# A change to a kernel

A Trainium2 kernel in raw Bass. Each change is traced through the code before it is run; then its result is given, and at the end why.

## The inputs

From the reference program:

~~~python
kernel_name = 'mk_prb_d1_jaxref_r8_3b02d2'
~~~

The reference program's inputs, by name, type and shape:

~~~text
L0_attn_hidden_states: float32 [2, 512, 512]
L0_attn_in_proj_w: float32 [18560, 512]
L0_attn_conv_w: float32 [10240, 1, 4]
L0_attn_conv_b: float32 [10240]
L0_attn_dt_bias: float32 [128]
L0_attn_A_log: float32 [128]
L0_attn_D: float32 [128]
L0_attn_norm_weight: float32 [8192]
L0_attn_out_proj_w: float32 [512, 8192]
L0_ffn_W: float32 [512, 512]
L0_ffn_b: float32 [512]
L0_ffn_A: float32 [8, 512, 16]
L0_ffn_B: float32 [8, 16, 512]
L0_ffn_p_scores: float32 [8]
~~~

## The kernel

This version passes the check below. Parts that the changes do not touch are left out, as marked.

~~~python
from contextlib import ExitStack
import concourse.bass as bass
from concourse import mybir
F32 = mybir.dt.float32
F32R = mybir.dt.float32r
BF16 = mybir.dt.bfloat16
ALU = mybir.AluOpType
ACT = mybir.ActivationFunctionType
AX_X = mybir.AxisListType.X
P = 128
BATCH = 2
SEQ = 512
T = BATCH * SEQ
HID = 512
KT = HID // P
HEADS = 128
HD = 64
NS = 128
G = 8
INTER = HEADS * HD
TAPS = 4
CH = 128
NC = SEQ // CH
TC = T // CH
TILES = INTER // P
RG = 8
KG = TILES // RG
EXPERTS, RANK = 8, 16
LN_EPS = 1e-5
RMS_EPS = 1e-5
FFN_EPS = 1e-6
CLAMP = 0.5
MASKED = -1e38
BODY = 4
ROUNDS = TILES // BODY
PAR_B, PAR_C = TILES, TILES + G
W_BIAS, W_D = TAPS, TAPS + 1
CREDIT = 2
# ... lines 39 to 42 left out
def layer_kernel(nc, x, w_pairs, w_dt, params, dt_bias, a_log, norm_w, w_out,
                 f_w, f_b, f_a, f_bm, f_p, out):
    pieces_dram = nc.dram_tensor("cs_pieces", [HEADS, 3, T], BF16, kind="Internal").ap()
    gated_dram = nc.dram_tensor("gated", [TILES, P, T], F32, kind="Internal").ap()
    ffn_dram = nc.dram_tensor("x_plus_ffn", [T, HID], F32, kind="Internal").ap()
    with ExitStack() as top:
        sems = ExitStack()
        top.enter_context(sems)
        def sem(name):
            return sems.enter_context(nc.semaphore(name))
        def alloc(stack):
            def sb(name, shape, dt=F32):
                return stack.enter_context(nc.sbuf_tensor(name, shape, dt))
            def pb(name, shape, dt=F32):
                return stack.enter_context(nc.psum_tensor(name, shape, dt))
            return sb, pb
        ffn_stored = sem("ffn_stored")
        gated_stored = [sem(f"gated_stored{b}") for b in range(BATCH)]
        with ExitStack() as front:
            sb, _ = alloc(front)
            ident = sb("ident", [P, P])
            x_hi = sb("x_hi", [P, KT, T], F32R)
            x_lo = sb("x_lo", [P, KT, T], F32R)
            par = sb("par", [P, TILES + 2 * G, 8])
            dt = sb("dt", [P, TC, HEADS])
# ... lines 68 to 90 left out
            with ExitStack() as one:
# ... lines 92 to 94 left out
                stats = sb("stats", [P, TC, 6])
                mv = sb("mv", [P, TC, 2])
                ln = sb("ln", [P, 4, TC])
                tri = sb("tri", [P, P])
                after = sb("after", [P, P])
                ones = sb("ones", [P, P])
                wd = sb("wd", [P, KT, HEADS])
# ... lines 102 to 343 left out
                    last.then_inc(whole_full, 1)
                bb.close()
            sb, pb = alloc(front)
            cb = sb("cb", [P, TC, G, CH])
            b_tok = sb("b_tok", [P, BATCH, NC - 1, G, NS])
            c_ch = sb("c_ch", [P, G, BATCH, NC - 1, CH])
            proj_bank = pb("proj_bank", [P, 2, SEQ])
            def tap_first(act, dst, b, now, done):
                act.activation(dst, proj_bank[:, b], ACT.Identity, scale=now[:, TAPS - 1:TAPS],
                               bias=now[:, W_BIAS:W_BIAS + 1]).then_inc(done, 1)
            def taps_rest(dve, dst, b, now, taps, before):
                for back in range(1, TAPS):
                    if back > 1:
                        dve.wait_ge(taps, before + back - 1)
                    dve.scalar_tensor_tensor(dst[:, back:], proj_bank[:, b, 0:SEQ - back],
                                             now[:, TAPS - 1 - back:TAPS - back], dst[:, back:],
                                             ALU.mult, ALU.add).then_inc(taps, 1)
            with ExitStack() as two:
# ... lines 362 to 370 left out
                def rounds(eng, one_group):
                    with eng.Fori(0, G // 2 - 1) as r:
                        for k in range(2):
                            one_group(r * 2 + k, k)
                    for k in range(2):
                        one_group(G - 2 + k, k)
                @block.sync
                def _(sp):
                    rounds(sp, lambda g, k: load_pair(sp, g + 2))
# ... lines 380 to 441 left out
                def _(dve):
# ... lines 443 to 448 left out
                    def keep(g, k):
                        for b in range(BATCH):
                            dve.wait_ge(turned, g * 2 + b + 1)
                            dve.tensor_scalar(b_tok[:, b, :, bass.ds(g, 1), :].rearrange("p c g n -> p c (g n)"),
                                              turn_bank[:, b, 0:(NC - 1) * CH].rearrange("p (c n) -> p c n", n=NS),
                                              1.0, None, ALU.mult).then_inc(turned_read, 1)
                        dve.wait_ge(cb_full, g + 1)
                        dve.tensor_scalar(cb[:, :, bass.ds(g, 1), :].rearrange("p c g n -> p c (g n)"),
                                          cb_bank[:].rearrange("p b (c n) -> p (b c) n", n=CH),
                                          1.0, None, ALU.mult).then_inc(cb_read, 1)
                    def both(g, k):
                        one(g + 1, 1 - k)
                        keep(g, k)
# ... lines 462 to 468 left out
                def _(pool):
                    def take(g, k):
                        for z in range(2):
                            pool.tensor_copy(par_now[:, k, z], par[:, bass.ds((PAR_B if z else PAR_C) + g, 1)].rearrange("p a w -> p (a w)")).then_inc(par_ready, 1)
                    take(0, 0)
                    take(1, 1)
                    def one(g, k):
                        split_lo(pool, g + 2, k)
                        if not isinstance(g, int) or g + 2 < G:
                            pool.wait_ge(taps, (g * 4 + 4) * (TAPS - 1))
                            take(g + 2, k)
                        pool.wait_ge(act_done, g * 4 + 2)
                        pool.tensor_copy(c_ch[:, bass.ds(g, 1)].rearrange("p g b c l -> p (g b) (c l)"),
                                         bc[:, k, 0].rearrange("p (b t) -> p b t", b=BATCH)[:, :, CH:]).then_inc(c_kept, 1)
                    rounds(pool, one)
                bb.close()
            with ExitStack() as three:
                sb, pb = alloc(three)
                hs = sb("hs", [P, 2, BATCH, SEQ])
                gate = sb("gate", [P, 2, BATCH, SEQ])
                xd = sb("xd", [P, BATCH, NC, P])
                xw = sb("xw", [P, BATCH, NC - 1, P])
                em = sb("em", [P, BATCH, NC, 2, CH])
                y = sb("y", [P, BATCH, NC, P])
                yg = sb("yg", [P, BATCH, SEQ])
                prev = sb("prev", [P, BATCH, NC - 1, P])
                seg_s = sb("seg_s", [P, 2, T], BF16)
                seg_l = sb("seg_l", [P, 2, 2, T], BF16)
                upper = sb("upper", [P, NC * CH], BF16)
                ident16 = sb("ident16", [P, P], BF16)
                par_now = sb("par_now3", [P, BODY, 8])
                seg_bank = pb("seg_bank", [P, NC, 2, CH])
                turn_bank = pb("turn_bank3", [P, NC, CH])
                diag_bank = pb("diag_bank", [P, NC, P])
                off_bank = pb("off_bank", [P, NC, P])
                state_bank = pb("state_bank", [P, NC, P])
                names = ("tap0", "taps", "hs_ready", "gate_ready", "filled", "hs_turned", "xd_ready", "xw_ready",
                         "seg_full", "exp_done", "m_ready", "states_full", "prev0", "prev_steps", "diag_full",
                         "off_full", "off_scaled", "y_ready", "y_turned", "skip_added", "gated")
                s = {n: sem("b3_" + n) for n in names}
                seg_loaded = [sem(f"seg_loaded{i}") for i in range(2)]
                consts, gate_filled, par_ready = sem("consts3"), sem("b3_gate_filled"), sem("par_ready3")
                STEPS = {"taps": TAPS - 1, "prev_steps": 4}
                def at(name, u):
                    return (u + (1 + CREDIT)) * STEPS.get(name, 1)
                def lend(eng, *owned):
                    for n in owned:
                        eng.sem_inc(s[n], CREDIT * STEPS.get(n, 1))
                def rounds(eng, tile):
                    with eng.Fori(0, ROUNDS - 1) as r:
                        for q in range(BODY):
                            tile(r * BODY + q, q, True, True)
                    for q in range(BODY):
                        t = TILES - BODY + q
                        tile(t, q, t + 1 < TILES, t + 2 < TILES)
# ... lines 524 to 526 left out
                block = bb.enter_context(nc.Block())
                @block.sync
                def _(sp):
                    sp.wait_ge(consts, 6)
                    for b in range(BATCH):
                        sp.sem_inc(gated_stored[b], 16)
                    def segments(t, slot):
                        rows = pieces_dram[bass.ds(t * 2, 2)]
                        sp.dma_start(seg_s[0:6, slot], rows.rearrange("h j n -> (h j) n")).then_inc(seg_loaded[slot], 16)
                        sp.dma_start(seg_l[6:9, slot], rows.rearrange("h j n -> j h n")).then_inc(seg_loaded[slot], 16)
                    segments(0, 0)
                    def tile(t, q, more, more2):
                        if more2:
                            load_pair(sp, t + (G + 2))
                        if more:
                            sp.wait_ge(s["seg_full"], at("seg_full", t * 2 - 1))
                            segments(t + 1, (q + 1) % 2)
                        for b in range(BATCH):
                            sp.wait_ge(s["gated"], at("gated", t * 2 + b))
                            sp.dma_start(gated_dram[bass.ds(t, 1), :, bass.ts(b, SEQ)].rearrange("a p n -> (a p) n"),
                                         yg[:, b]).then_inc(gated_stored[b], 16)
                    rounds(sp, tile)
                    for b in range(BATCH):
                        sp.wait_ge(gated_stored[b], 16 * (TILES + 1))
                @block.tensor
                def _(pe):
                    lend(pe, "filled", "hs_turned", "seg_full", "states_full", "diag_full", "off_full", "y_turned")
                    def fill(t, slot, z, b, part=None):
                        if part != 1:
                            if z == 0 and b == 0:
                                pe.wait_ge(ring["lo"], t + (G + 1))
                            if z == 0:
                                pe.wait_ge(s["gate_ready"], at("gate_ready", t * 2 + (b - 2)))
                            else:
                                pe.wait_ge(s["taps"], at("taps", t * 2 + b))
                        toks = slice(b * SEQ, (b + 1) * SEQ)
                        ks = range(KT) if part is None else range(part * KT // 2, (part + 1) * KT // 2)
                        for k in ks:
                            last = mm3(pe, proj_bank[:, b], w_hi[:, slot, z, k], w_lo[:, slot, z, k],
                                       x_hi[:, k, toks], x_lo[:, k, toks], k == 0, k == KT - 1)
                        if part != 0:
                            last.then_inc(s["filled"] if z == 0 else gate_filled, 1)
                    def turn_hs(t, q, b):
                        u = t * 2 + b
                        pe.wait_ge(s["hs_ready"], at("hs_ready", u))
                        pe.wait_ge(s["skip_added"], at("skip_added", u - 1))
                        for c in range(NC):
                            last = pe.transpose(turn_bank[:, c], hs[:, q % 2, b, bass.ts(c, CH)], ident[:])
                        last.then_inc(s["hs_turned"], 1)
                    def segs(t, q, b):
                        u = t * 2 + b
                        if b == 0:
                            pe.wait_ge(seg_loaded[q % 2], (t + (2 - q % 2)) * 16)
                        pe.wait_ge(s["exp_done"], at("exp_done", u - 1))
                        for c in range(NC):
                            if c % 2 == 0:
                                pe.matmul(seg_bank[:, c:c + 2], ident16[:], upper[:], start=True, stop=False)
                            last = pe.matmul(seg_bank[:, c], seg_s[:, q % 2, bass.ts(NC * b + c, CH)],
                                             seg_l[:, q % 2, :, bass.ts(NC * b + c, CH)], start=False, stop=c % 2 == 1)
                        last.then_inc(s["seg_full"], 1)
                    def states(t, q, b):
                        u = t * 2 + b
                        pe.wait_ge(s["xw_ready"], at("xw_ready", u))
                        pe.wait_ge(s["prev_steps"], at("prev_steps", u - 1))
                        for h in range(2):
                            for c in range(NC - 1):
                                last = pe.matmul(state_bank[:, c, bass.ts(h, HD)], b_tok[:, b, c, 2 * q + h],
                                                 xw[:, b, c, bass.ts(h, HD)], start=True, stop=True)
                        last.then_inc(s["states_full"], 1)
                    def diag(t, q, b):
                        u = t * 2 + b
                        pe.wait_ge(s["m_ready"], at("m_ready", u))
                        pe.wait_ge(s["xd_ready"], at("xd_ready", u))
                        pe.wait_ge(s["y_ready"], at("y_ready", u - 1))
                        for c in range(NC):
                            for h in range(2):
                                last = pe.matmul(diag_bank[:, c, bass.ts(h, HD)], em[:, b, c, h],
                                                 xd[:, b, c, bass.ts(h, HD)], start=True, stop=True)
                        last.then_inc(s["diag_full"], 1)
                    def off(t, q, b):
                        u = t * 2 + b
                        pe.wait_ge(s["prev_steps"], at("prev_steps", u))
                        pe.wait_ge(s["off_scaled"], at("off_scaled", u - 1))
                        for h in range(2):
                            for c in range(NC - 1):
                                last = pe.matmul(off_bank[:, c, bass.ts(h, HD)], c_ch[:, 2 * q + h, b, c],
                                                 prev[:, b, c, bass.ts(h, HD)], start=True, stop=True)
                        last.then_inc(s["off_full"], 1)
                    def turn_y(t, q, b):
                        u = t * 2 + b
                        pe.wait_ge(s["y_ready"], at("y_ready", u))
                        pe.wait_ge(s["xd_ready"], at("xd_ready", t * 2 + 1))
                        for c in range(NC):
                            last = pe.transpose(turn_bank[:, c], y[:, b, c], ident[:])
                        last.then_inc(s["y_turned"], 1)
                    pe.wait_ge(consts, 6)
                    for z in range(2):
                        for b in range(BATCH):
                            fill(0, 0, z, b)
                    def tile(t, q, more, more2):
                        slot = (q + 1) % 2
                        turn_hs(t, q, 0)
                        segs(t, q, 0)
                        if more:
                            fill(t + 1, slot, 0, 0)
                        turn_hs_second(t, q)
                        segs(t, q, 1)
                        states(t, q, 0)
                        diag(t, q, 0)
                        if more:
                            fill(t + 1, slot, 0, 1)
                        off(t, q, 0)
                        if more:
                            fill(t + 1, slot, 1, 0)
                        turn_y(t, q, 0)
                        states(t, q, 1)
                        diag(t, q, 1)
                        if more:
                            fill(t + 1, slot, 1, 1, 0)
                        off(t, q, 1)
                        if more:
                            fill(t + 1, slot, 1, 1, 1)
                        pe.wait_ge(s["skip_added"], at("skip_added", t * 2))
                        turn_y(t, q, 1)
                    def turn_hs_second(t, q):
                        u = t * 2 + 1
                        pe.wait_ge(s["hs_ready"], at("hs_ready", u))
                        pe.wait_ge(s["xd_ready"], at("xd_ready", u - 1))
                        for c in range(NC):
                            last = pe.transpose(turn_bank[:, c], hs[:, q % 2, 1, bass.ts(c, CH)], ident[:])
                        last.then_inc(s["hs_turned"], 1)
                    rounds(pe, tile)
                @block.scalar
                def _(act):
                    lend(act, "tap0", "hs_ready", "gate_ready", "exp_done", "prev0")
                    def silu_hs(t, par_t, b):
                        u = t * 2 + b
                        act.wait_ge(s["taps"], at("taps", u))
                        act.activation(hs[:, par_t, b], hs[:, par_t, b], ACT.Silu).then_inc(s["hs_ready"], 1)
                    def exps(t, b):
                        u = t * 2 + b
                        act.wait_ge(s["seg_full"], at("seg_full", u))
                        act.wait_ge(s["diag_full"], at("diag_full", u - 2))
                        act.activation(em[:, b], seg_bank[:], ACT.Exp).then_inc(s["exp_done"], 1)
                    def first_state(t, b):
                        u = t * 2 + b
                        act.wait_ge(s["states_full"], at("states_full", u))
                        act.wait_ge(s["off_full"], at("off_full", u - 2))
                        act.activation(prev[:, b, 0], state_bank[:, 0], ACT.Copy).then_inc(s["prev0"], 1)
                    for b in range(BATCH):
                        act.wait_ge(s["filled"], at("filled", b))
                        act.wait_ge(par_ready, 1)
                        tap_first(act, hs[:, 0, b], b, par_now[:, 0], s["tap0"])
                    for b in range(BATCH):
                        silu_hs(0, 0, b)
                    for b in range(BATCH):
                        act.wait_ge(gate_filled, b + 1)
                        act.activation(gate[:, 0, b], proj_bank[:, b], ACT.Silu).then_inc(s["gate_ready"], 1)
                    def tile(t, q, more, more2):
                        nxt = (q + 1) % 2
                        exps(t, 0)
                        if more2:
                            act.wait_ge(gate_filled, t * 2 + 2)
                            split_hi(act, t + (G + 2), q % 2)
                        if more:
                            tap_next(t, q, 0)
                        exps(t, 1)
                        first_state(t, 0)
                        if more:
                            tap_next(t, q, 1)
                            silu_hs(t + 1, nxt, 0)
                            silu_hs(t + 1, nxt, 1)
                            silu_gate_next(t, nxt, 0)
                        first_state(t, 1)
                        if more:
                            silu_gate_next(t, nxt, 1)
                    def tap_next(t, q, b):
                        u = t * 2 + 2 + b
                        act.wait_ge(s["filled"], at("filled", u))
                        act.wait_ge(s["skip_added"], at("skip_added", t * 2 - 2 + b))
                        act.wait_ge(par_ready, t + 2)
                        tap_first(act, hs[:, (q + 1) % 2, b], b, par_now[:, (q + 1) % BODY], s["tap0"])
                    def silu_gate_next(t, nxt, b):
                        act.wait_ge(gate_filled, t * 2 + (3 + b))
                        act.wait_ge(s["gated"], at("gated", t * 2 - 2 + b))
                        act.activation(gate[:, nxt, b], proj_bank[:, b], ACT.Silu).then_inc(s["gate_ready"], 1)
                    rounds(act, tile)
                @block.vector
                def _(dve):
                    lend(dve, "taps", "xd_ready", "m_ready", "prev_steps", "off_scaled", "y_ready", "skip_added")
                    def conv(t, q, b):
                        u = t * 2 + b
                        dve.wait_ge(s["tap0"], at("tap0", u))
                        taps_rest(dve, hs[:, q % 2, b], b, par_now[:, q % BODY], s["taps"], at("taps", u - 1))
                    def scale_hs(t, b):
                        u = t * 2 + b
                        dve.wait_ge(s["hs_turned"], at("hs_turned", u))
                        dve.wait_ge(s["diag_full"], at("diag_full", u - 2))
                        dve.wait_ge(s["xw_ready"], at("xw_ready", u - 2))
                        dve.tensor_tensor(by_head(xd[:, b]), by_head(turn_bank[:]),
                                          head(dt[:, NC * b:NC * (b + 1)], t).to_broadcast([P, NC, 2, HD]),
                                          ALU.mult).then_inc(s["xd_ready"], 1)
                    def mix(t, q, b):
                        u = t * 2 + b
                        dve.wait_ge(s["exp_done"], at("exp_done", u))
                        dve.tensor_tensor(em[:, b], em[:, b], cb[:, NC * b:NC * (b + 1), 2 * q:2 * q + 2],
                                          ALU.mult).then_inc(s["m_ready"], 1)
                    def carry(t, b):
                        u = t * 2 + b
                        dve.wait_ge(s["prev0"], at("prev0", u))
                        for c in range(1, NC - 1):
                            if c > 1:
                                dve.wait_ge(s["prev_steps"], at("prev_steps", u - 1) + 2 * (c - 1))
                            for h in range(2):
                                d = bass.ts(h, HD)
                                e = whole[:, b, c - 1, bass.ds(t * 2 + h, 1)]
                                dve.scalar_tensor_tensor(prev[:, b, c, d], prev[:, b, c - 1, d], e,
                                                         state_bank[:, c, d], ALU.mult, ALU.add).then_inc(s["prev_steps"], 1)
                    def join(t, b):
                        u = t * 2 + b
                        dve.wait_ge(s["off_full"], at("off_full", u))
                        dve.wait_ge(s["y_turned"], at("y_turned", u - 2))
                        dve.tensor_tensor(by_head(y[:, b, 1:]), by_head(off_bank[:, 0:NC - 1]),
                                          head(from_start[:, b], t).to_broadcast([P, NC - 1, 2, HD]),
                                          ALU.mult).then_inc(s["off_scaled"], 1)
                        dve.tensor_copy(y[:, b, 0], diag_bank[:, 0])
                        dve.wait_ge(s["off_scaled"], at("off_scaled", u))
                        dve.tensor_tensor(y[:, b, 1:], y[:, b, 1:], diag_bank[:, 1:], ALU.add).then_inc(s["y_ready"], 1)
                    def skip(t, q, b):
                        u = t * 2 + b
                        dve.wait_ge(s["y_turned"], at("y_turned", u))
                        dve.wait_ge(gated_stored[b], (t + 1) * 16)
                        dve.scalar_tensor_tensor(yg[:, b], hs[:, q % 2, b],
                                                 par_now[:, q, W_D:W_D + 1],
                                                 turn_bank[:].rearrange("p c l -> p (c l)"),
                                                 ALU.mult, ALU.add).then_inc(s["skip_added"], 1)
                    for b in range(BATCH):
                        conv(0, 0, b)
                    def tile(t, q, more, more2):
                        scale_hs(t, 0)
                        mix(t, q, 0)
                        if more:
                            conv(t + 1, q + 1, 0)
                        scale_hs(t, 1)
                        mix(t, q, 1)
                        carry(t, 0)
                        if more:
                            conv(t + 1, q + 1, 1)
                        join(t, 0)
                        skip(t, q, 0)
                        carry(t, 1)
                        join(t, 1)
                        skip(t, q, 1)
                    rounds(dve, tile)
                @block.gpsimd
                def _(pool):
                    pool.memset(seg_s[:], 0.0).then_inc(consts, 1)
                    pool.memset(seg_l[:], 0.0).then_inc(consts, 1)
                    pool.memset(upper[:], 0.0).then_inc(consts, 1)
                    pool.wait_ge(consts, 3)
                    pool.affine_select(out=upper[:].rearrange("p (c l) -> p c l", l=CH), in_=upper[:].rearrange("p (c l) -> p c l", l=CH),
                                       compare_op=ALU.is_ge, fill=MASKED, base=0, pattern=[[0, NC], [1, CH]], channel_multiplier=-1)
                    pool.tensor_copy(ident16[:], ident[:])
                    pool.memset(seg_s[0:9], 1.0)
                    pool.memset(seg_l[0:6, :, 1], -1.0)
                    pool.memset(seg_l[0:3, :, 0], -1.0).then_inc(consts, 1)
                    pool.wait_ge(consts, 4)
                    pool.memset(seg_l[0:3, :, 1], 0.0).then_inc(consts, 1)
                    pool.drain().then_inc(consts, 1)
                    lend(pool, "xw_ready", "gated")
                    def decay(t, b):
                        u = t * 2 + b
                        pool.wait_ge(s["xd_ready"], at("xd_ready", u))
                        pool.wait_ge(s["states_full"], at("states_full", u - 2))
                        pool.tensor_tensor(by_head(xw[:, b]), by_head(xd[:, b, 0:NC - 1]),
                                           head(to_end[:, b], t).to_broadcast([P, NC - 1, 2, HD]),
                                           ALU.mult).then_inc(s["xw_ready"], 1)
                    def gating(t, q, b):
                        u = t * 2 + b
                        pool.wait_ge(s["skip_added"], at("skip_added", u))
                        pool.wait_ge(s["gate_ready"], at("gate_ready", u))
                        pool.tensor_tensor(yg[:, b], yg[:, b], gate[:, q % 2, b], ALU.mult).then_inc(s["gated"], 1)
                    def take(t, q):
                        pool.tensor_copy(par_now[:, q % BODY], par[:, bass.ds(t, 1)].rearrange("p a w -> p (a w)")).then_inc(par_ready, 1)
                    take(0, 0)
                    take(1, 1)
                    def tile(t, q, more, more2):
                        if more2:
                            take(t + 2, q + 2)
                        decay(t, 0)
                        decay(t, 1)
                        if more2:
                            split_lo(pool, t + (G + 2), q % 2)
                        gating(t, q, 0)
                        gating(t, q, 1)
                    rounds(pool, tile)
                bb.close()
        with ExitStack() as four:
            sb, pb = alloc(four)
            OB, GB = 4, 4
# ... lines 827 to 844 left out
            LEND = 16
# ... lines 846 to 857 left out
            def _(sp):
                sp.dma_start(nw[:], norm_w).then_inc(acc_loaded, 16)
                sp.dma_start(acc[:], ffn_dram.rearrange("(c p) d -> p c d", p=P)).then_inc(acc_loaded, 16)
                def group(j, k):
                    sp.wait_ge(s4["o_lo"], at4(j * KG - 1))
                    sp.dma_start(o_raw[:], w_out[bass.ds(j, 1)].rearrange("a p k n -> (a p) k n")).then_inc(o_loaded, 16)
                    for b in range(BATCH):
                        sp.wait_ge(s4["lo"], at4(j * TC + (NC * b - NC - 1)))
                        sp.wait_ge(s4["sq"], at4(j * TC + (NC * b - NC - 1)))
                        sp.dma_start(g_raw[:, b], gated_dram[bass.ds(j * KG, KG), :, bass.ts(b, SEQ)].rearrange("k p n -> p k n")).then_inc(g_loaded[b], 16)
                groups(sp, group)
                for c in range(TC):
                    sp.wait_ge(s4["added"], at4((RG - 1) * TC + c))
                    sp.dma_start(out.rearrange("(c p) d -> p c d", p=P)[:, c], acc[:, c]).then_inc(out_stored, 16)
                sp.wait_ge(out_stored, 16 * TC)
# ... lines 873 to 944 left out
            def _(pe):
                lend4(pe, "sum_full", "out_full")
                pe.wait_ge(ready4, 1)
                def group(j, k):
                    pe.wait_ge(s4["o_lo"], at4(j * KG + (KG - 1)))
                    for c in range(TC):
                        n = j * TC + c
                        pe.wait_ge(s4["lo"], at4(n))
                        pe.wait_ge(s4["added"], at4(n - OB))
                        for i in range(KG):
                            last = mm3(pe, out_bank[:, c % OB], g_hi[:, c % GB, i], g_lo[:, c % GB, i],
                                       o_hi[:, k, i], o_lo[:, k, i], i == 0, i == KG - 1)
                        last.then_inc(s4["out_full"], 1)
                        pe.wait_ge(s4["red"], at4(n))
                        pe.wait_ge(s4["ms"], at4(n - 2))
                        pe.matmul(sum_bank[:, c % 2, 0:2], g_red[:, c % 2], one_col[:], start=True, stop=True).then_inc(s4["sum_full"], 1)
                groups(pe, group)
            bb.close()
def kernel(L0_attn_hidden_states, L0_attn_in_proj_w, L0_attn_conv_w, L0_attn_conv_b, L0_attn_dt_bias, L0_attn_A_log,
# ... lines 964 to 967 left out
    c = np.ascontiguousarray
    x = np.asarray(L0_attn_hidden_states).reshape(T, HID)
    w = np.asarray(L0_attn_in_proj_w)
    tiles = w[:INTER * 2 + 2 * G * NS].reshape(-1, P, KT, P).transpose(0, 3, 2, 1)
    gate_t, hs_t = tiles[:TILES], tiles[TILES:2 * TILES]
    b_t, c_t = tiles[2 * TILES:2 * TILES + G], tiles[2 * TILES + G:]
    pairs = np.concatenate([np.stack([c_t, b_t], axis=2), np.stack([hs_t, gate_t], axis=2)])
    w_dt = w[INTER * 2 + 2 * G * NS:].reshape(HEADS, KT, P).transpose(2, 1, 0)
    params = np.zeros((P, TILES + 2 * G, 8), w.dtype)
    params[:, :, :TAPS] = np.asarray(L0_attn_conv_w).reshape(-1, P, TAPS).transpose(1, 0, 2)
    params[:, :, W_BIAS] = np.asarray(L0_attn_conv_b).reshape(-1, P).T
    params[:, :TILES, W_D] = np.repeat(np.asarray(L0_attn_D), HD).reshape(TILES, P).T
    w_out = np.asarray(L0_attn_out_proj_w).reshape(HID, RG, KG, P).transpose(1, 3, 2, 0)
    arrays = {
        "x": x,
        "w_pairs": pairs,
        "w_dt": w_dt,
        "params": params,
        "dt_bias": np.asarray(L0_attn_dt_bias),
        "a_log": np.asarray(L0_attn_A_log),
        "norm_w": np.asarray(L0_attn_norm_weight).reshape(TILES, P).T,
        "w_out": w_out,
        "f_w": np.asarray(L0_ffn_W).reshape(HID, KT, P).transpose(2, 1, 0),
        "f_b": np.asarray(L0_ffn_b),
# ... lines 992 to 997 left out
    args = [nc.dram_tensor(k, v.shape, mybir.dt.from_np(v.dtype), kind="ExternalInput").ap() for k, v in arrays.items()]
    out = nc.dram_tensor("out", (T, HID), F32, kind="ExternalOutput").ap()
# ... lines 1000 to 1003 left out
~~~

## The check

Each version is built for the chip and then run in the instruction-level simulator with its race detector on. The run must end, and the outputs must be finite and agree with the reference within bounds. A version can fail by a data race, a semaphore race, a deadlock, NaN or inf, wrong values, a read of memory that it has not written, or a refusal by the build. The simulator fills memory that was never written with NaN and refuses most reads of bytes that still belong to an earlier tile.

## Change 1, to the kernel above

~~~diff
--- before.py
+++ after.py
@@ -30,8 +30,7 @@
 RMS_EPS = 1e-5
 FFN_EPS = 1e-6
 CLAMP = 0.5
-MASKED = -1e38
-BODY = 4
+BODY = G
 ROUNDS = TILES // BODY
 PAR_B, PAR_C = TILES, TILES + G
 W_BIAS, W_D = TAPS, TAPS + 1
@@ -61,6 +60,7 @@
         with ExitStack() as front:
             sb, _ = alloc(front)
             ident = sb("ident", [P, P])
+            tri = sb("tri", [P, P])
             x_hi = sb("x_hi", [P, KT, T], F32R)
             x_lo = sb("x_lo", [P, KT, T], F32R)
             par = sb("par", [P, TILES + 2 * G, 8])
@@ -95,7 +95,6 @@
                 stats = sb("stats", [P, TC, 6])
                 mv = sb("mv", [P, TC, 2])
                 ln = sb("ln", [P, 4, TC])
-                tri = sb("tri", [P, P])
                 after = sb("after", [P, P])
                 ones = sb("ones", [P, P])
                 wd = sb("wd", [P, KT, HEADS])
@@ -453,9 +452,10 @@
                                               turn_bank[:, b, 0:(NC - 1) * CH].rearrange("p (c n) -> p c n", n=NS),
                                               1.0, None, ALU.mult).then_inc(turned_read, 1)
                         dve.wait_ge(cb_full, g + 1)
-                        dve.tensor_scalar(cb[:, :, bass.ds(g, 1), :].rearrange("p c g n -> p c (g n)"),
+                        dve.tensor_tensor(cb[:, :, bass.ds(g, 1), :].rearrange("p c g n -> p c (g n)"),
                                           cb_bank[:].rearrange("p b (c n) -> p (b c) n", n=CH),
-                                          1.0, None, ALU.mult).then_inc(cb_read, 1)
+                                          tri[:].rearrange("p (c l) -> p c l", c=1).to_broadcast([P, TC, CH]),
+                                          ALU.mult).then_inc(cb_read, 1)
                     def both(g, k):
                         one(g + 1, 1 - k)
                         keep(g, k)
@@ -483,6 +483,7 @@
                     rounds(pool, one)
                 bb.close()
             with ExitStack() as three:
+                PAR = 4
                 sb, pb = alloc(three)
                 hs = sb("hs", [P, 2, BATCH, SEQ])
                 gate = sb("gate", [P, 2, BATCH, SEQ])
@@ -494,9 +495,7 @@
                 prev = sb("prev", [P, BATCH, NC - 1, P])
                 seg_s = sb("seg_s", [P, 2, T], BF16)
                 seg_l = sb("seg_l", [P, 2, 2, T], BF16)
-                upper = sb("upper", [P, NC * CH], BF16)
-                ident16 = sb("ident16", [P, P], BF16)
-                par_now = sb("par_now3", [P, BODY, 8])
+                par_now = sb("par_now3", [P, PAR, 8])
                 seg_bank = pb("seg_bank", [P, NC, 2, CH])
                 turn_bank = pb("turn_bank3", [P, NC, CH])
                 diag_bank = pb("diag_bank", [P, NC, P])
@@ -527,7 +526,7 @@
                 block = bb.enter_context(nc.Block())
                 @block.sync
                 def _(sp):
-                    sp.wait_ge(consts, 6)
+                    sp.wait_ge(consts, 5)
                     for b in range(BATCH):
                         sp.sem_inc(gated_stored[b], 16)
                     def segments(t, slot):
@@ -551,8 +550,8 @@
                 @block.tensor
                 def _(pe):
                     lend(pe, "filled", "hs_turned", "seg_full", "states_full", "diag_full", "off_full", "y_turned")
-                    def fill(t, slot, z, b, part=None):
-                        if part != 1:
+                    def fill(t, slot, z, b, ks=range(KT)):
+                        if ks[0] == 0:
                             if z == 0 and b == 0:
                                 pe.wait_ge(ring["lo"], t + (G + 1))
                             if z == 0:
@@ -560,16 +559,15 @@
                             else:
                                 pe.wait_ge(s["taps"], at("taps", t * 2 + b))
                         toks = slice(b * SEQ, (b + 1) * SEQ)
-                        ks = range(KT) if part is None else range(part * KT // 2, (part + 1) * KT // 2)
                         for k in ks:
                             last = mm3(pe, proj_bank[:, b], w_hi[:, slot, z, k], w_lo[:, slot, z, k],
                                        x_hi[:, k, toks], x_lo[:, k, toks], k == 0, k == KT - 1)
-                        if part != 0:
+                        if ks[-1] == KT - 1:
                             last.then_inc(s["filled"] if z == 0 else gate_filled, 1)
                     def turn_hs(t, q, b):
                         u = t * 2 + b
                         pe.wait_ge(s["hs_ready"], at("hs_ready", u))
-                        pe.wait_ge(s["skip_added"], at("skip_added", u - 1))
+                        pe.wait_ge(s["xd_ready"], at("xd_ready", u - 1))
                         for c in range(NC):
                             last = pe.transpose(turn_bank[:, c], hs[:, q % 2, b, bass.ts(c, CH)], ident[:])
                         last.then_inc(s["hs_turned"], 1)
@@ -579,19 +577,15 @@
                             pe.wait_ge(seg_loaded[q % 2], (t + (2 - q % 2)) * 16)
                         pe.wait_ge(s["exp_done"], at("exp_done", u - 1))
                         for c in range(NC):
-                            if c % 2 == 0:
-                                pe.matmul(seg_bank[:, c:c + 2], ident16[:], upper[:], start=True, stop=False)
                             last = pe.matmul(seg_bank[:, c], seg_s[:, q % 2, bass.ts(NC * b + c, CH)],
-                                             seg_l[:, q % 2, :, bass.ts(NC * b + c, CH)], start=False, stop=c % 2 == 1)
+                                             seg_l[:, q % 2, :, bass.ts(NC * b + c, CH)], start=True, stop=True)
                         last.then_inc(s["seg_full"], 1)
                     def states(t, q, b):
                         u = t * 2 + b
                         pe.wait_ge(s["xw_ready"], at("xw_ready", u))
                         pe.wait_ge(s["prev_steps"], at("prev_steps", u - 1))
-                        for h in range(2):
-                            for c in range(NC - 1):
-                                last = pe.matmul(state_bank[:, c, bass.ts(h, HD)], b_tok[:, b, c, 2 * q + h],
-                                                 xw[:, b, c, bass.ts(h, HD)], start=True, stop=True)
+                        for c in range(NC - 1):
+                            last = pe.matmul(state_bank[:, c], b_tok[:, b, c, q], xw[:, b, c], start=True, stop=True)
                         last.then_inc(s["states_full"], 1)
                     def diag(t, q, b):
                         u = t * 2 + b
@@ -606,20 +600,17 @@
                     def off(t, q, b):
                         u = t * 2 + b
                         pe.wait_ge(s["prev_steps"], at("prev_steps", u))
-                        pe.wait_ge(s["off_scaled"], at("off_scaled", u - 1))
-                        for h in range(2):
-                            for c in range(NC - 1):
-                                last = pe.matmul(off_bank[:, c, bass.ts(h, HD)], c_ch[:, 2 * q + h, b, c],
-                                                 prev[:, b, c, bass.ts(h, HD)], start=True, stop=True)
+                        pe.wait_ge(s["skip_added"], at("skip_added", u - 1))
+                        for c in range(NC - 1):
+                            last = pe.matmul(off_bank[:, c], c_ch[:, q, b, c], prev[:, b, c], start=True, stop=True)
                         last.then_inc(s["off_full"], 1)
                     def turn_y(t, q, b):
                         u = t * 2 + b
                         pe.wait_ge(s["y_ready"], at("y_ready", u))
-                        pe.wait_ge(s["xd_ready"], at("xd_ready", t * 2 + 1))
                         for c in range(NC):
-                            last = pe.transpose(turn_bank[:, c], y[:, b, c], ident[:])
+                            last = pe.transpose(off_bank[:, c], y[:, b, c], ident[:])
                         last.then_inc(s["y_turned"], 1)
-                    pe.wait_ge(consts, 6)
+                    pe.wait_ge(consts, 5)
                     for z in range(2):
                         for b in range(BATCH):
                             fill(0, 0, z, b)
@@ -629,7 +620,7 @@
                         segs(t, q, 0)
                         if more:
                             fill(t + 1, slot, 0, 0)
-                        turn_hs_second(t, q)
+                        turn_hs(t, q, 1)
                         segs(t, q, 1)
                         states(t, q, 0)
                         diag(t, q, 0)
@@ -642,19 +633,11 @@
                         states(t, q, 1)
                         diag(t, q, 1)
                         if more:
-                            fill(t + 1, slot, 1, 1, 0)
+                            fill(t + 1, slot, 1, 1, range(1))
                         off(t, q, 1)
                         if more:
-                            fill(t + 1, slot, 1, 1, 1)
-                        pe.wait_ge(s["skip_added"], at("skip_added", t * 2))
+                            fill(t + 1, slot, 1, 1, range(1, KT))
                         turn_y(t, q, 1)
-                    def turn_hs_second(t, q):
-                        u = t * 2 + 1
-                        pe.wait_ge(s["hs_ready"], at("hs_ready", u))
-                        pe.wait_ge(s["xd_ready"], at("xd_ready", u - 1))
-                        for c in range(NC):
-                            last = pe.transpose(turn_bank[:, c], hs[:, q % 2, 1, bass.ts(c, CH)], ident[:])
-                        last.then_inc(s["hs_turned"], 1)
                     rounds(pe, tile)
                 @block.scalar
                 def _(act):
@@ -685,27 +668,27 @@
                     def tile(t, q, more, more2):
                         nxt = (q + 1) % 2
                         exps(t, 0)
+                        if more:
+                            tap_next(t, q, 0)
+                        exps(t, 1)
+                        first_state(t, 0)
                         if more2:
                             act.wait_ge(gate_filled, t * 2 + 2)
                             split_hi(act, t + (G + 2), q % 2)
                         if more:
-                            tap_next(t, q, 0)
-                        exps(t, 1)
-                        first_state(t, 0)
-                        if more:
                             tap_next(t, q, 1)
                             silu_hs(t + 1, nxt, 0)
-                            silu_hs(t + 1, nxt, 1)
                             silu_gate_next(t, nxt, 0)
                         first_state(t, 1)
                         if more:
+                            silu_hs(t + 1, nxt, 1)
                             silu_gate_next(t, nxt, 1)
                     def tap_next(t, q, b):
                         u = t * 2 + 2 + b
                         act.wait_ge(s["filled"], at("filled", u))
                         act.wait_ge(s["skip_added"], at("skip_added", t * 2 - 2 + b))
                         act.wait_ge(par_ready, t + 2)
-                        tap_first(act, hs[:, (q + 1) % 2, b], b, par_now[:, (q + 1) % BODY], s["tap0"])
+                        tap_first(act, hs[:, (q + 1) % 2, b], b, par_now[:, (q + 1) % PAR], s["tap0"])
                     def silu_gate_next(t, nxt, b):
                         act.wait_ge(gate_filled, t * 2 + (3 + b))
                         act.wait_ge(s["gated"], at("gated", t * 2 - 2 + b))
@@ -717,7 +700,7 @@
                     def conv(t, q, b):
                         u = t * 2 + b
                         dve.wait_ge(s["tap0"], at("tap0", u))
-                        taps_rest(dve, hs[:, q % 2, b], b, par_now[:, q % BODY], s["taps"], at("taps", u - 1))
+                        taps_rest(dve, hs[:, q % 2, b], b, par_now[:, q % PAR], s["taps"], at("taps", u - 1))
                     def scale_hs(t, b):
                         u = t * 2 + b
                         dve.wait_ge(s["hs_turned"], at("hs_turned", u))
@@ -729,8 +712,9 @@
                     def mix(t, q, b):
                         u = t * 2 + b
                         dve.wait_ge(s["exp_done"], at("exp_done", u))
-                        dve.tensor_tensor(em[:, b], em[:, b], cb[:, NC * b:NC * (b + 1), 2 * q:2 * q + 2],
-                                          ALU.mult).then_inc(s["m_ready"], 1)
+                        dve.scalar_tensor_tensor(em[:, b], em[:, b], 1.0,
+                                                 cb[:, NC * b:NC * (b + 1), q:q + 1].to_broadcast([P, NC, 2, CH]),
+                                                 ALU.min, ALU.mult).then_inc(s["m_ready"], 1)
                     def carry(t, b):
                         u = t * 2 + b
                         dve.wait_ge(s["prev0"], at("prev0", u))
@@ -757,22 +741,22 @@
                         dve.wait_ge(s["y_turned"], at("y_turned", u))
                         dve.wait_ge(gated_stored[b], (t + 1) * 16)
                         dve.scalar_tensor_tensor(yg[:, b], hs[:, q % 2, b],
-                                                 par_now[:, q, W_D:W_D + 1],
-                                                 turn_bank[:].rearrange("p c l -> p (c l)"),
+                                                 par_now[:, q % PAR, W_D:W_D + 1],
+                                                 off_bank[:].rearrange("p c l -> p (c l)"),
                                                  ALU.mult, ALU.add).then_inc(s["skip_added"], 1)
                     for b in range(BATCH):
                         conv(0, 0, b)
                     def tile(t, q, more, more2):
                         scale_hs(t, 0)
                         mix(t, q, 0)
+                        scale_hs(t, 1)
                         if more:
                             conv(t + 1, q + 1, 0)
-                        scale_hs(t, 1)
                         mix(t, q, 1)
                         carry(t, 0)
+                        join(t, 0)
                         if more:
                             conv(t + 1, q + 1, 1)
-                        join(t, 0)
                         skip(t, q, 0)
                         carry(t, 1)
                         join(t, 1)
@@ -782,15 +766,11 @@
                 def _(pool):
                     pool.memset(seg_s[:], 0.0).then_inc(consts, 1)
                     pool.memset(seg_l[:], 0.0).then_inc(consts, 1)
-                    pool.memset(upper[:], 0.0).then_inc(consts, 1)
-                    pool.wait_ge(consts, 3)
-                    pool.affine_select(out=upper[:].rearrange("p (c l) -> p c l", l=CH), in_=upper[:].rearrange("p (c l) -> p c l", l=CH),
-                                       compare_op=ALU.is_ge, fill=MASKED, base=0, pattern=[[0, NC], [1, CH]], channel_multiplier=-1)
-                    pool.tensor_copy(ident16[:], ident[:])
+                    pool.wait_ge(consts, 2)
                     pool.memset(seg_s[0:9], 1.0)
                     pool.memset(seg_l[0:6, :, 1], -1.0)
                     pool.memset(seg_l[0:3, :, 0], -1.0).then_inc(consts, 1)
-                    pool.wait_ge(consts, 4)
+                    pool.wait_ge(consts, 3)
                     pool.memset(seg_l[0:3, :, 1], 0.0).then_inc(consts, 1)
                     pool.drain().then_inc(consts, 1)
                     lend(pool, "xw_ready", "gated")
@@ -807,7 +787,7 @@
                         pool.wait_ge(s["gate_ready"], at("gate_ready", u))
                         pool.tensor_tensor(yg[:, b], yg[:, b], gate[:, q % 2, b], ALU.mult).then_inc(s["gated"], 1)
                     def take(t, q):
-                        pool.tensor_copy(par_now[:, q % BODY], par[:, bass.ds(t, 1)].rearrange("p a w -> p (a w)")).then_inc(par_ready, 1)
+                        pool.tensor_copy(par_now[:, q % PAR], par[:, bass.ds(t, 1)].rearrange("p a w -> p (a w)")).then_inc(par_ready, 1)
                     take(0, 0)
                     take(1, 1)
                     def tile(t, q, more, more2):
@@ -968,24 +948,32 @@
     c = np.ascontiguousarray
     x = np.asarray(L0_attn_hidden_states).reshape(T, HID)
     w = np.asarray(L0_attn_in_proj_w)
-    tiles = w[:INTER * 2 + 2 * G * NS].reshape(-1, P, KT, P).transpose(0, 3, 2, 1)
-    gate_t, hs_t = tiles[:TILES], tiles[TILES:2 * TILES]
-    b_t, c_t = tiles[2 * TILES:2 * TILES + G], tiles[2 * TILES + G:]
+    def paired(a, width):
+        return a.reshape(RG, 2, G, width, -1).transpose(0, 2, 1, 3, 4).reshape(a.shape)
+    def tiled(a):
+        return a.reshape(-1, P, KT, P).transpose(0, 3, 2, 1)
+    conv_dim = INTER + 2 * G * NS
+    gate_w, conv_w, dt_w = w[:INTER], w[INTER:INTER + conv_dim], w[INTER + conv_dim:]
+    hs_t, gate_t = tiled(paired(conv_w[:INTER], HD)), tiled(paired(gate_w, HD))
+    b_t, c_t = tiled(conv_w[INTER:INTER + G * NS]), tiled(conv_w[INTER + G * NS:])
     pairs = np.concatenate([np.stack([c_t, b_t], axis=2), np.stack([hs_t, gate_t], axis=2)])
-    w_dt = w[INTER * 2 + 2 * G * NS:].reshape(HEADS, KT, P).transpose(2, 1, 0)
-    params = np.zeros((P, TILES + 2 * G, 8), w.dtype)
-    params[:, :, :TAPS] = np.asarray(L0_attn_conv_w).reshape(-1, P, TAPS).transpose(1, 0, 2)
-    params[:, :, W_BIAS] = np.asarray(L0_attn_conv_b).reshape(-1, P).T
-    params[:, :TILES, W_D] = np.repeat(np.asarray(L0_attn_D), HD).reshape(TILES, P).T
-    w_out = np.asarray(L0_attn_out_proj_w).reshape(HID, RG, KG, P).transpose(1, 3, 2, 0)
+    w_dt = paired(dt_w, 1).reshape(HEADS, KT, P).transpose(2, 1, 0)
+    table = np.zeros((conv_dim, 8), w.dtype)
+    table[:, :TAPS] = np.asarray(L0_attn_conv_w).reshape(conv_dim, TAPS)
+    table[:, W_BIAS] = np.asarray(L0_attn_conv_b)
+    table[:INTER, W_D] = np.repeat(np.asarray(L0_attn_D), HD)
+    table[:INTER] = paired(table[:INTER], HD)
+    params = table.reshape(-1, P, 8).transpose(1, 0, 2)
+    norm_w = paired(np.asarray(L0_attn_norm_weight), HD).reshape(TILES, P).T
+    w_out = paired(np.asarray(L0_attn_out_proj_w).T, HD).reshape(RG, KG, P, HID).transpose(0, 2, 1, 3)
     arrays = {
         "x": x,
         "w_pairs": pairs,
         "w_dt": w_dt,
         "params": params,
-        "dt_bias": np.asarray(L0_attn_dt_bias),
-        "a_log": np.asarray(L0_attn_A_log),
-        "norm_w": np.asarray(L0_attn_norm_weight).reshape(TILES, P).T,
+        "dt_bias": paired(np.asarray(L0_attn_dt_bias), 1),
+        "a_log": paired(np.asarray(L0_attn_A_log), 1),
+        "norm_w": norm_w,
         "w_out": w_out,
         "f_w": np.asarray(L0_ffn_W).reshape(HID, KT, P).transpose(2, 1, 0),
         "f_b": np.asarray(L0_ffn_b),
~~~

### Trace

1. Hunks in order.
 - Constants: `MASKED` goes, `BODY = G` (8, so `ROUNDS` = 8).
 - `tri` moves from `one` to `front`.
 - `keep`: the `cb` evacuation becomes `tensor_tensor` with `tri`.
 - Phase three: `PAR = 4`; `upper` and `ident16` go; `par_now3` has `PAR` slots.
 - `consts` waits 6→5.
 - `fill` takes `ks`; `turn_hs` waits `xd_ready`.
 - `segs` uses start and stop on every matmul; `states` and `off` use 128-wide matmuls with group `q`.
 - `off` waits `skip_added`; `turn_y` writes `off_bank`; `turn_hs_second` goes.
 - ACT: `split_hi` and `silu_hs(t+1, nxt, 1)` move later.
 - DVE: `mix` becomes `scalar_tensor_tensor` min/mult; `scale_hs(t,1)` and `join(t,0)` move earlier; `skip` reads `off_bank`.
 - Pool: constants shorter, `take` modulo `PAR`.
 - Host: `paired` permutes heads.

2. Host permutation. `reshape(RG, 2, G, width, -1).transpose(0, 2, 1, 3, 4)` puts original head 16·rg + 8·h + g at tile t = 8·rg + g, half h. The old code used group `2 * q + h` with q = t mod 4, which is head mod 8. The new head mod 8 is g = t mod 8 = q for both halves. Tile 0 holds heads 0 and 8, tile 13 holds 21 and 29, tile 63 holds 119 and 127. Groups 0, 5 and 7 match `b_tok[:, b, c, q]`.

3. Is every head-indexed array permuted? hs and gate weights, `dt_w`, the hs part of `table` with W_D, `norm_w`, `w_out`, `dt_bias` and `a_log` are. `w_out` becomes (RG, P, KG, HID), the old shape. B and C rows of `table` stay in place from row 8192 = tile 64 = `PAR_B`. The permutation stays inside one rg of 16 heads, so the tiles in each output group keep their set. Sizes divide: 8192/(8·2·8·64) = 1, 128/(8·2·8·1) = 1. Consistent.

4. Mask. The old `affine_select` kept l − p ≥ 0. Now `cb` is multiplied by `tri`, whose fill lies in left-out lines; a prefix-sum stationary operand with ones at k ≤ m would be the same triangle, but the printed lines do not show it. `tri` sits in `front`, so its bytes are not reused by phases two or three, and `bb.close()` precedes phase two. Legality: `cb_bank` is the only PSUM input, `tri` is in SBUF, shapes [P, 8, 128]. Allowed.

5. Without masking, `Exp` sees positive sums and may give inf. The `ALU.min` with 1.0 comes first, so inf becomes 1, then multiplies a `cb` that is 0 there. On the kept side the exponent is at most about 0, so min alters only rounding. inf × 0 does not occur. An inf does sit in `em` briefly; no printed check rejects it.

6. New `mix` operand. in1 is `cb[:, .., q:q+1].to_broadcast([P, NC, 2, CH])`: steps 1024, 0, 1 with counts 4, 2, 128, which cannot merge to two free dimensions. The Trainium skill's page on DVE scalar operands says that the layout with three 3-D patterns has no immediate. Is a three-dimensional in1 with immediate 1.0 refused? The input and output `em[:, b]` are contiguous and could merge. The layout of `scalar_tensor_tensor` itself is not stated, and the other printed uses have fewer dimensions. This remains open as a build risk.

7. `segs`. Each `seg_bank[:, c]` is 256 fp32, two per bank. The second start clears bits, not data, by the skill's PSUM page, and the first group is already finished. Results for c = 0 and 1 survive. `states` and `off` write disjoint 128-column parts of one bank, each a closed group.

8. Banks. `turn_bank` is now read only by `scale_hs`, so `turn_hs(u)` waiting `xd_ready` u−1 covers it; for u = 0, `at` gives 2, which `lend` supplies. `off_bank`: `off(u)` writes, `join` reads, `turn_y(u)` writes after `y_ready`, `skip` reads after `y_turned`, and `off(u+1)` waits `skip_added` at u. Every conflict is ordered. `diag_bank` is read before `y_ready`, which `diag(u+1)` awaits.

9. Constants on Pool: incs 1, 2 from the memsets, wait 2; 3 from `seg_l[0:3, :, 0]`, wait 3; 4, then the drain gives 5. Waiters ask 5. The overlapping `seg_l[0:6, :, 1]` rows lie on partitions 0–15, one core's share, and precede the incrementing memset. Counts agree.

10. `par_now` slots. `take(t+2)` writes slot (t+2) mod 4, last used by t−2; the preceding `gating(t-1)` waited `skip_added` of t−1, after `skip(t-2)`. `skip` uses `q % PAR`; q = 7 reads slot 3, t = 7 likewise.

11. Deadlock, middle trip t. PE `turn_hs(t,1)` needs `xd_ready(t,0)`, which DVE gives first. Of trip t's counts, DVE `scale_hs(t,1)` waits only for that transpose. `conv(t+1,0)` needs ACT `tap_next(t,0)`, fed by a fill placed before `turn_hs(t,1)`. `exps(t,1)` releases `mix(t,1)`; `first_state(t,0)` releases `carry(t,0)`; PE `off(t,0)` releases `join(t,0)`, all earlier in PE order than `turn_y(t,0)`.

12. Second half. ACT `silu_gate_next(t,0)` needs `fill(t+1, slot, 1, 0)`, after `off(t,0)` and `taps` of (t+1,0), both met. `first_state(t,1)` needs `states(t,1)`, behind `turn_y(t,0)`, behind `join(t,0)`, which no longer waits for `conv(t+1,1)`. `skip(t,0)` precedes `off(t,1)`. `silu_hs(t+1,1)` runs before the next `turn_hs(t+1,1)`. The last trip drops all `more` parts. No cycle in printed lines.

13. `split_hi` moved later: fill of t+1 uses the split made in tile t−1, so ACT tile t−1 must pass `first_state(t-1,0)`, which does not depend on that fill. Slot t mod 2 is free at `gate_filled` 2t+2. The `split_hi`, `split_lo` and `load_pair` bodies are left out.

14. `fill`: `range(1)` waits without incrementing; `range(1, KT)` increments without waiting. start at k = 0 and stop at 3 hold, and interleaved `off` uses another bank.

15. Space: phase three gains 512 B and loses 1280 B; phase two gains 512 B, total not formable.

16. Weighing: no race, cycle or wrong index was found. The riskiest moved access is `turn_y` into `off_bank`, closed by `pe.wait_ge(s["skip_added"], at("skip_added", u - 1))` together with the `y_ready` wait. The remaining doubt is the three-dimensional broadcast in `scalar_tensor_tensor`, which would be a build refusal. The forecast is a pass, with that refusal next.

Verdict before the run: it passes the check (chance of passing: 63 in 100).

### Result

The version was refused by the build.

~~~text
AssertionError: scalar_tensor_tensor: in1 lowers to [[8192, 128], [1024, 4], [0, 2], [1, 128]], which has 3 free dimensions of more than one element; the compiler back end takes at most two besides the partition dimension (contiguous dimensions merge: slice or rearrange the operand so that they do, or issue one scalar_tensor_tensor per outer index) (the compiler back end: "ScalarTensorTensor instruction requires 2D or 3D inputs")
  line 764, in _: rounds(dve, tile)
  line 519, in rounds: tile(r * BODY + q, q, True, True)
  line 751, in tile: mix(t, q, 0)
  line 715, in mix: dve.scalar_tensor_tensor(em[:, b], em[:, b], 1.0,
~~~

## Trying a fix

Step 6 found it: in1 of `mix` keeps [1024, 4], [0, 2], [1, 128], three free dimensions where the build takes two. The repair must issue one instruction per half `h` without broadcasting, and increment `m_ready` only after the second, because the waits expect one count per `u`.

~~~diff
--- before.py
+++ after.py
@@ -713,7 +713,9 @@
                         u = t * 2 + b
                         dve.wait_ge(s["exp_done"], at("exp_done", u))
-                        dve.scalar_tensor_tensor(em[:, b], em[:, b], 1.0,
-                                                 cb[:, NC * b:NC * (b + 1), q:q + 1].to_broadcast([P, NC, 2, CH]),
-                                                 ALU.min, ALU.mult).then_inc(s["m_ready"], 1)
+                        for h in range(2):
+                            last = dve.scalar_tensor_tensor(em[:, b, :, h], em[:, b, :, h], 1.0,
+                                                            cb[:, NC * b:NC * (b + 1), q],
+                                                            ALU.min, ALU.mult)
+                        last.then_inc(s["m_ready"], 1)
                     def carry(t, b):
                         u = t * 2 + b
~~~

Per half, `em` has free dimensions [256, 4], [1, 128] and `cb` has [1024, 4], [1, 128], so each operand has two. The halves are disjoint, and the single increment follows both on the in-order Vector queue, as `y_ready` already does after an unsignalled copy. Space is unchanged. Remaining risks are an inf passing through `em`, the left-out fill of `tri`, and a fault in the reordered waits that the refusal hid. A pass is likelier. Chance of passing: 82 in 100.

The patched version produced NaN or inf.

~~~text
NonfiniteError: dt.float32@seg_bank_set:[[1024, 128], [1, 1024]]_acted has 42259 nonfinite elements, 32.241058349609375%
~~~

### A second try, on top of the first

The first try cured the refusal; a fault that it hid now shows. The message reports 42259 nonfinite elements, 32.24 percent of 128 x 1024, in the ScalarE result read from `seg_bank`, which is `exps`. The change removed the matmul of `ident16` and `upper` that put -1e38 where l < p. There the difference of the pieces is positive, and `Exp` overflows to inf. `ALU.min` in `mix` comes after `Exp`, too late for this check, as step 5 overlooked. The exponent must be bounded before `Exp`. Restoring `upper` would undo the change's aim. ScalarE can form max(-s, 0) into `em` with `Relu` and scale -1, then take `Exp` with scale -1, giving exp(min(s, 0)). The second instruction reads the first's output, so a semaphore must separate them.

~~~diff
--- before.py
+++ after.py
@@ -504,5 +504,5 @@
                 names = ("tap0", "taps", "hs_ready", "gate_ready", "filled", "hs_turned", "xd_ready", "xw_ready",
                          "seg_full", "exp_done", "m_ready", "states_full", "prev0", "prev_steps", "diag_full",
-                         "off_full", "off_scaled", "y_ready", "y_turned", "skip_added", "gated")
+                         "off_full", "off_scaled", "y_ready", "y_turned", "skip_added", "gated", "clamped")
                 s = {n: sem("b3_" + n) for n in names}
                 seg_loaded = [sem(f"seg_loaded{i}") for i in range(2)]
@@ -642,5 +642,5 @@
                 @block.scalar
                 def _(act):
-                    lend(act, "tap0", "hs_ready", "gate_ready", "exp_done", "prev0")
+                    lend(act, "tap0", "hs_ready", "gate_ready", "exp_done", "prev0", "clamped")
                     def silu_hs(t, par_t, b):
                         u = t * 2 + b
@@ -651,5 +651,7 @@
                         act.wait_ge(s["seg_full"], at("seg_full", u))
                         act.wait_ge(s["diag_full"], at("diag_full", u - 2))
-                        act.activation(em[:, b], seg_bank[:], ACT.Exp).then_inc(s["exp_done"], 1)
+                        act.activation(em[:, b], seg_bank[:], ACT.Relu, scale=-1.0).then_inc(s["clamped"], 1)
+                        act.wait_ge(s["clamped"], at("clamped", u))
+                        act.activation(em[:, b], em[:, b], ACT.Exp, scale=-1.0).then_inc(s["exp_done"], 1)
                     def first_state(t, b):
                         u = t * 2 + b
~~~

Every `Exp` argument is now at most zero, so its result is at most one, and `tri` zeroes the masked side through `cb`. The lent 2 plus u + 1 increments make u + 3, exactly `at("clamped", u)`, so the wait is met. `exp_done` still follows the `seg_bank` read. No buffer is added, only one semaphore. Risks are the left-out fill of `tri`, the semaphore total and a hidden fault in the reordered waits. A pass is likely. Chance of passing: 85 in 100.

The patched version passed the check.

The run confirms that the two patches together pass the check; the patched version was not run on a chip. The patch cures the fault, but `exps` now needs a second ScalarE instruction and a wait, and `mix` two instructions. `ALU.min` with 1.0 in `mix` is now redundant. By the code of `mix`, that `min` would have taken each inf to 1 before it could reach the outputs, so the second patch removes an intermediate value that the check refuses; no run showed wrong outputs. The first try's "must issue one instruction per half" is too strong: the message asks only that each operand come down to two free dimensions, and one instruction per chunk would do that too.

## Why change 1 failed

Neighbouring free dimensions merge only if the outer step equals the inner step times the inner count, and by the message `scalar_tensor_tensor` takes at most two of more than one element. Before the change `mix` was a `tensor_tensor` whose two heads lay side by side in `cb`, so they merged with the columns.

The second rule is that the check refuses a nonfinite result of a ScalarE activation, not only in the outputs. A bound must therefore stand before `Exp`. Before the change the -1e38 fill was that bound, since `Exp` of it is 0.

On a chip. The build refuses this version, so no program exists and nothing reaches a chip.

The trace in hindsight. Step 6 met the fault and left it: "steps 1024, 0, 1 with counts 4, 2, 128, which cannot merge to two free dimensions" is exactly the refused pattern, yet the step closed as "open as a build risk" and step 16 forecast a pass. The printed code gave a hint: the full-width operands of the other `scalar_tensor_tensor` calls (`taps_rest`, `carry`, `skip`) come down to one free run, while `scale_hs` and `decay` use `tensor_tensor` for their broadcasts over chunk, half and column. The line about three 3-D patterns concerns a layout without immediates, while `mix` needs the immediate 1.0, so that layout could not serve it.

Step 5 was wrong too: it let an inf sit in `em` because "no printed check rejects it", though the check lists NaN or inf among the failures without limiting it to the outputs. The run of the first try failed on just that. The patched version avoids it, since minus the `Relu` of the negated sum is never positive.

To carry over. When a `tensor_tensor` becomes a `scalar_tensor_tensor`, write each operand as [step, count] pairs, merge neighbours, and count the free dimensions left: the build takes at most two, and a step-0 broadcast between two strided dimensions leaves three. When a mask moves from before `Exp` to after it, bound the exponent first, because the check can refuse an inf that a later `min` would remove.
